# A change to a kernel

A Trainium2 kernel in Tile. Each change is traced through the code before it is run; then its result is given, and at the end why.

## The reference

~~~python
import numpy as np
import jax
import jax.numpy as jnp
def _softmax(x, axis=-1):
    return jax.nn.softmax(x, axis=axis)
def _gelu(x):
    return jax.nn.gelu(x, approximate=True)
def _silu(x):
    return jax.nn.silu(x)
def _sigmoid(x):
    return jax.nn.sigmoid(x)
def _layernorm(x, axis=-1, eps=1e-05):
    m = jnp.mean(x, axis=axis, keepdims=True)
    v = jnp.var(x, axis=axis, keepdims=True)
    return (x - m) / jnp.sqrt(v + eps)
def _scatter_add(tgt, idx, src, axis=0):
    return tgt.at[idx].add(src)
def _segment_sum(src, seg, n):
    return jax.ops.segment_sum(src, seg, n)
kernel_name = 'mk_gnn_preln_d1_gnn_r8_06bf6d'
def setup_inputs(seed: int=0):
    np.random.seed(seed)
    _w = jnp.asarray
    def _rec_inputs():
        import jax
        import jax.numpy as jnp
        _gk = jax.random.key(seed)
        x = -0.0003713 + 1 * jax.random.normal(jax.random.fold_in(_gk, 1), (12500, 256), jnp.float32)
        _s = jax.random.randint(jax.random.fold_in(_gk, 2), (100000,), 0, 12500, jnp.int32)
        _d = jax.random.randint(jax.random.fold_in(_gk, 3), (100000,), 0, 12500, jnp.int32)
        _loop = jnp.arange(12500, dtype=jnp.int32)
        src = jnp.concatenate([_s, _d, _loop])
        dst = jnp.concatenate([_d, _s, _loop])
        _o = jnp.argsort(dst, stable=True)
        src = src[_o]
        dst = dst[_o]
        edge_type_8 = jax.random.randint(jax.random.fold_in(_gk, 12), (212500,), 0, 8, jnp.int32)
        return (x, src, dst, edge_type_8)
    x, src, dst, edge_type_8 = _rec_inputs()
    def _L0_gnn_setup():
        import jax, jax.numpy as jnp
        import numpy as np
        N_NODES = 6250
        N_EDGES = 100000
        IN_FEAT = 256
        OUT_FEAT = 256
        NUM_RELS = 8
        ALPHA = 0.5
        key = jax.random.key(seed)
        k1, k2, k3, k4, k5, k6 = jax.random.split(key, 6)
        x = jax.random.normal(k1, (N_NODES, IN_FEAT), dtype=jnp.float32)
        edge_index = jax.random.randint(k2, (2, N_EDGES), 0, N_NODES, dtype=jnp.int64)
        edge_type = jax.random.randint(k3, (N_EDGES,), 0, NUM_RELS, dtype=jnp.int64)
        gain = float(np.sqrt(2.0))
        lim_w = gain * float(np.sqrt(6.0 / (IN_FEAT + OUT_FEAT)))
        weight = jax.random.uniform(k4, (NUM_RELS, IN_FEAT, OUT_FEAT), dtype=jnp.float32, minval=-lim_w, maxval=lim_w)
        loop_weight = jax.random.uniform(k5, (IN_FEAT, OUT_FEAT), dtype=jnp.float32, minval=-lim_w, maxval=lim_w)
        h_bias = jnp.zeros((OUT_FEAT,), dtype=jnp.float32)
        return {'edge_index': edge_index, 'x': x, 'edge_type': edge_type, 'weight': weight, 'h_bias': h_bias, 'loop_weight': loop_weight}
    _L0_gnn_all = _L0_gnn_setup()
    _L0_gnn_in = {k: v for k, v in _L0_gnn_all.items() if k in ('weight', 'h_bias', 'loop_weight')}
    del _L0_gnn_all
    return {'x': x, 'src': src, 'dst': dst, 'edge_type_8': edge_type_8, 'L0_gnn_weight': _L0_gnn_in['weight'], 'L0_gnn_h_bias': _L0_gnn_in['h_bias'], 'L0_gnn_loop_weight': _L0_gnn_in['loop_weight']}
def reference(x, src, dst, edge_type_8, L0_gnn_weight, L0_gnn_h_bias, L0_gnn_loop_weight):
    import jax
    import jax.numpy as jnp
    def _L0_gnn_ref(edge_index, x, edge_type, weight, h_bias, loop_weight):
        import jax, jax.numpy as jnp
        import numpy as np
        N_NODES = 6250
        N_EDGES = 100000
        IN_FEAT = 256
        OUT_FEAT = 256
        NUM_RELS = 8
        ALPHA = 0.5
        num_nodes = x.shape[0]
        src, dst = (edge_index[0], edge_index[1])
        hx = jnp.einsum('ni,rio->rno', x, weight)
        msg = hx[edge_type, src]
        agg = jax.ops.segment_sum(msg, dst, num_segments=num_nodes)
        node_repr = agg * jnp.asarray(ALPHA, x.dtype) ** 0.5
        node_repr = node_repr + h_bias
        loop_message = x @ loop_weight
        node_repr = node_repr + loop_message * jnp.asarray(1.0 - ALPHA, x.dtype) ** 0.5
        return node_repr
    edge_index = jnp.stack([src, dst])
    h = jnp.maximum(_layernorm(x, axis=-1), 0.0)
    x = x + _L0_gnn_ref(edge_index, h, edge_type_8, L0_gnn_weight, L0_gnn_h_bias, L0_gnn_loop_weight)
    return x
_drawn_inputs = setup_inputs
def setup_inputs(seed=0):
    import zlib
    import numpy as np
    out = dict(_drawn_inputs(seed))
    spreads = {'L0_gnn_h_bias': (0.0, 0.31)}
    factors = {}
    for name, (base, spread) in spreads.items():
        noise = np.random.default_rng([zlib.crc32(name.encode()), seed]).standard_normal(out[name].shape)
        drawn = base * np.exp(spread * noise) if base else spread * noise
        out[name] = jnp.asarray(drawn.astype(out[name].dtype))
    for name, factor in factors.items():
        out[name] = (out[name] * factor).astype(out[name].dtype)
    return out
~~~

## The kernel

This version passes the check below.

~~~python
import dataclasses
from contextlib import ExitStack
import concourse.bass as bass
import concourse.tile as tile
from concourse import mybir
from concourse.masks import make_identity, make_lower_triangular
from concourse._compat import with_exitstack
F32 = mybir.dt.float32
BF16 = mybir.dt.bfloat16
I32 = mybir.dt.int32
AF = mybir.ActivationFunctionType
ALU = mybir.AluOpType
AX = mybir.AxisListType
PSUM = bass.MemoryType.PSUM
DRAM = bass.MemoryType.DRAM
SYNC_DEP = mybir.DependencyInfo(mybir.DependencyClass.Sync, mybir.DependencyReason.DATA)
DVE = mybir.EngineType.DVE
P = 128
EPS = 1e-5
ALPHA = 0.5
XG = 4
WIN = 16
GROUP = 384
SLOTS = 3
RING = GROUP * SLOTS
MSGS = 30
AHEAD = 27
OH_AHEAD = 3
BATCH = 4
NORMS = 3
SPLIT = 6
LATE = 8
PREP = 30
REGS = 16
class Plan:
    def __init__(self, N, E):
        self.NT = NT = -(-E // P)
        self.slack = 6.5 * (E / 4) ** 0.5 / P + 1.0
        self.rate = rate = E / (N * P)
        self.starts = list(range(0, N, GROUP))
        self.ends = self.starts[1:] + [N]
        self.NG = NG = len(self.starts)
        self.last = [min(NT - 1, int((e + 2) * rate + self.slack) + 1) for e in self.ends]
        self.last[-1] = NT - 1
        self.first = [
            max(0, int((s - WIN - 2) * rate - self.slack) - 1) if s else 0 for s in self.starts]
def general_path(tc, x, src, dst, etype, bias, out, h32, w, wl, ident):
    nc = tc.nc
    N, D = x.shape
    E = src.shape[0]
    KC = D // P
    R = w.shape[2] // D
    with tc.tile_pool(name="gd", bufs=1, space=DRAM) as gd, \
            tc.tile_pool(name="gc", bufs=1) as gc, \
            tc.tile_pool(name="gs", bufs=1) as gs, \
            tc.tile_pool(name="gp", bufs=1, space=PSUM) as gp:
        hx = gd.tile([N * R, D], F32, name="hx")
        acc = gd.tile([N + P, D], F32, name="gacc")
        before = gc.tile([P, P], F32, name="before")
        make_lower_triangular(nc, before, val=1.0, diag=False)
        spare = gc.tile([P, 1], F32, name="spare")
        nc.gpsimd.iota(spare, pattern=[[0, 1]], base=N, channel_multiplier=1,
                       allow_small_or_imprecise_dtypes=True)
        bias_bc = gc.tile([P, D], F32, name="bias_bc")
        nc.sync.dma_start(
            bias_bc, bass.AP(tensor=bias.tensor, offset=bias.offset, ap=[[0, P], [1, D]]))
        def at(a, start, n):
            return a[start : start + n] if isinstance(start, int) else a[bass.ds(start, n)]
        def nodes(d0, n):
            hr = gs.tile([P, D], F32, name="g_hr")
            nc.sync.dma_start(hr[:n], at(h32, d0, n))
            xr = gs.tile([P, D], F32, name="g_xr")
            nc.sync.dma_start(xr[:n], at(x, d0, n))
            pt = gp.tile([P, KC, P], F32, name="g_pt")
            for c in range(KC):
                nc.tensor.transpose(pt[:, c, :n], hr[:n, c * P : (c + 1) * P], ident[:n, :n])
            ht = gs.tile([P, KC, P], F32, name="g_ht")
            nc.vector.tensor_copy(ht[:, :, :n], pt[:, :, :n])
            ph = gp.tile([P, D], F32, name="g_ph")
            for c in range(KC):
                nc.tensor.matmul(ph[:n], ht[:, c, :n], wl[:, c, :], start=(c == 0), stop=(c == KC - 1))
            nc.vector.tensor_add(xr[:n], xr[:n], ph[:n])
            nc.vector.tensor_add(xr[:n], xr[:n], bias_bc[:n])
            nc.sync.dma_start(at(acc, d0, n), xr[:n])
            hs = gs.tile([P, R, D], F32, name="g_hs")
            for r in range(R):
                pr = gp.tile([P, D], F32, name="g_pr")
                for c in range(KC):
                    nc.tensor.matmul(
                        pr[:n], ht[:, c, :n], w[:, c, r * D : (r + 1) * D],
                        start=(c == 0), stop=(c == KC - 1))
                nc.vector.tensor_copy(hs[:n, r, :], pr[:n])
            nc.sync.dma_start(
                at(hx.rearrange("(n r) d -> n r d", r=R), d0, n), hs[:n])
        def edges(e0, n):
            column = [[1, n], [1, 1]]
            c = {}
            for name, a in (("s", src), ("d", dst), ("t", etype)):
                i = gs.tile([P, 1], I32, name=f"g_{name}")
                nc.sync.dma_start(i[:n], at(a, e0, n).rearrange("(p q) -> p q", q=1))
                c[name] = gs.tile([P, 1], F32, name=f"g_{name}f")
                nc.vector.tensor_copy(c[name][:n], i[:n])
            row = gs.tile([P, P], I32, name="g_row")
            nc.sync.dma_start(row[:n, :n], at(dst, e0, n).unsqueeze(0).to_broadcast([n, n]))
            same = gs.tile([P, P], F32, name="g_same")
            nc.vector.tensor_copy(same[:n, :n], row[:n, :n])
            nc.vector.tensor_scalar(same[:n, :n], same[:n, :n], c["d"][:n], None, op0=ALU.is_equal)
            earlier = gs.tile([P, P], F32, name="g_earlier")
            nc.vector.tensor_mul(earlier[:n, :n], same[:n, :n], before[:n, :n])
            moved = gs.tile([P, 1], F32, name="g_moved")
            nc.vector.tensor_reduce(moved[:n], earlier[:n, :n], AX.X, ALU.max)
            away = gs.tile([P, 1], F32, name="g_away")
            nc.vector.tensor_sub(away[:n], spare[:n], c["d"][:n])
            nc.vector.tensor_mul(away[:n], away[:n], moved[:n])
            to = gs.tile([P, 1], I32, name="g_to")
            nc.vector.tensor_add(to[:n], away[:n], c["d"][:n])
            of = gs.tile([P, 1], I32, name="g_of")
            nc.vector.scalar_tensor_tensor(
                of[:n], c["s"][:n], float(R), c["t"][:n], op0=ALU.mult, op1=ALU.add)
            m = gs.tile([P, D], F32, name="g_m")
            nc.gpsimd.indirect_dma_start(
                out=m[:n], out_offset=None, in_=hx[:, :],
                in_offset=bass.IndirectOffsetOnAxis(ap=of[:n, 0:1], axis=0))
            ps = gp.tile([P, D], F32, name="g_ps")
            nc.tensor.matmul(ps[:n], same[:n, :n], m[:n], start=True, stop=True)
            ss = gs.tile([P, D], F32, name="g_ss")
            nc.vector.tensor_copy(ss[:n], ps[:n])
            nc.gpsimd.indirect_dma_start(
                out=acc[:, :], out_offset=bass.IndirectOffsetOnAxis(ap=to[:n, 0:1], axis=0),
                in_=ss[:n], in_offset=None, compute_op=ALU.add)
        for body, total in ((nodes, N), (edges, E)):
            if total // P:
                with tc.For_i(0, total // P * P, P) as i:
                    body(i, P)
            if total % P:
                body(total // P * P, total % P)
        nc.sync.dma_start(out, acc[:N])
@with_exitstack
def kernel_body(
    ctx: ExitStack,
    tc: tile.TileContext,
    x: bass.AP,
    src: bass.AP,
    dst: bass.AP,
    etype: bass.AP,
    weight: bass.AP,
    bias: bass.AP,
    loop_weight: bass.AP,
    out: bass.AP,
):
    nc = tc.nc
    N, D = x.shape
    E = src.shape[0]
    R = weight.shape[0]
    KC = D // P
    assert R * WIN == P and KC * R * WIN <= 512
    plan = Plan(N, E)
    NJ = N // P
    NM = NJ * P
    NR = N - NM
    NT = plan.NT
    NTF = E // P
    EL = E - (NT - 1) * P
    NB = -(-NT // P)
    scale = ALPHA**0.5
    loop_scale = (1.0 - ALPHA) ** 0.5
    dram = ctx.enter_context(tc.tile_pool(name="dram", bufs=1, space=DRAM))
    h32 = dram.tile([N, D], F32, name="h32")
    htab = dram.tile([N, 3 * D], BF16, name="htab")
    const = ctx.enter_context(tc.tile_pool(name="const", bufs=1))
    ident = const.tile([P, P], F32, name="ident")
    iota_i = const.tile([P, P], I32, name="iota_i")
    iota_f = const.tile([P, P], F32, name="iota_f")
    iota_b = const.tile([P, P], BF16, name="iota_b")
    eps = const.tile([P, 1], F32, name="eps")
    ones = const.tile([P, 1], F32, name="ones")
    zero = const.tile([P, 1], F32, name="zero")
    bias_t = const.tile([P, KC], F32, name="bias_t")
    w = const.tile([P, KC, R * D], F32, name="w")
    wl = const.tile([P, KC, D], F32, name="wl")
    gidx = const.tile([P, NB * P], I32, name="gidx")
    col = const.tile([P, NB * P], F32, name="col")
    low = const.tile([P, NB], F32, name="low")
    high = const.tile([P, NB], F32, name="high")
    counts = const.tile([P, NB], F32, name="counts")
    flag = const.tile([1, 1], I32, name="flag")
    NK = -(-N // RING)
    wraps = const.tile([P, NK], F32, name="wraps")
    def edges(t):
        return P if t < NTF else EL
    with ExitStack() as main:
        ring = main.enter_context(tc.tile_pool(name="ringp", bufs=1))
        acc = ring.tile([P, KC, R, RING + 2 * WIN], F32, name="acc")
        ep = main.enter_context(tc.tile_pool(name="ep", bufs=2))
        rowp = main.enter_context(tc.tile_pool(name="rowp", bufs=4))
        splitp = main.enter_context(tc.tile_pool(name="splitp", bufs=2))
        small = main.enter_context(tc.tile_pool(name="small", bufs=4))
        msgs = main.enter_context(tc.tile_pool(name="msgs", bufs=MSGS))
        ohs = main.enter_context(tc.tile_pool(name="ohs", bufs=OH_AHEAD + 3))
        dense = main.enter_context(tc.tile_pool(name="dense", bufs=1))
        rows = main.enter_context(tc.tile_pool(name="rows", bufs=3))
        ps_e = main.enter_context(tc.tile_pool(name="ps_e", bufs=4, space=PSUM))
        ps_d = main.enter_context(tc.tile_pool(name="ps_d", bufs=1, space=PSUM))
        msg, oh, offsets, kind = {}, {}, {}, {}
        added, zeroed = {}, {}
        state = {"h32": None, "htab": None}
        def load_indices(b):
            nat = {}
            for name, a, pad in (("s", src, 0), ("d", dst, -1), ("t", etype, 0)):
                n = ep.tile([P, P], I32, name=f"nat_{name}")
                full = min(P, NTF - b * P)
                if full < P:
                    nc.vector.memset(n, pad)
                e0 = b * P * P
                if full:
                    nc.sync.dma_start(
                        n[:full, :], a[e0 : e0 + full * P].rearrange("(p q) -> p q", q=P))
                if full < P and NTF < NT:
                    nc.sync.dma_start(
                        n[full : full + 1, :EL], a[NTF * P : E].rearrange("(p q) -> p q", p=1))
                nat[name] = n
            return nat
        def put(b, cols, dtype_f, to):
            pt = ps_d.tile([P, D], F32, name="ptr")
            nc.tensor.transpose(pt[:, :P], cols, ident)
            nc.vector.tensor_copy(to[:, b * P : (b + 1) * P], pt[:, :P])
        def sources(b, nat):
            sf = ep.tile([P, P], F32, name="sf")
            nc.vector.tensor_copy(sf, nat["s"])
            put(b, sf, I32, gidx)
        def columns(b, nat):
            base = small.tile([P, 1], F32, name="base")
            nc.vector.tensor_scalar(
                base, nat["d"][:, 0:1], low[:, b : b + 1], high[:, b : b + 1], op0=ALU.max, op1=ALU.min)
            rel = ep.tile([P, P], F32, name="rel")
            nc.vector.tensor_scalar(rel, nat["d"], base, None, op0=ALU.subtract)
            ok = ep.tile([P, P], F32, name="ok")
            nc.vector.tensor_scalar(ok, rel, 0.0, None, op0=ALU.is_ge)
            nc.vector.scalar_tensor_tensor(ok, rel, float(WIN), ok, op0=ALU.is_lt, op1=ALU.mult)
            nc.vector.scalar_tensor_tensor(rel, nat["t"], float(WIN), rel, op0=ALU.mult, op1=ALU.add)
            nc.vector.scalar_tensor_tensor(rel, rel, 1.0, ok, op0=ALU.add, op1=ALU.mult)
            nc.vector.tensor_reduce(counts[:, b : b + 1], ok, AX.X, ALU.add)
            put(b, rel, F32, col)
            return base
        def places(b, base):
            wrapped = small.tile([P, NK], F32, name="wrapped")
            nc.vector.tensor_scalar(wrapped, wraps, base, None, op0=ALU.is_lt)
            turns = small.tile([P, 1], F32, name="turns")
            nc.vector.tensor_reduce(turns, wrapped, AX.X, ALU.add)
            pos = small.tile([P, 1], F32, name="pos")
            nc.vector.scalar_tensor_tensor(pos, turns, float(-RING), base, op0=ALU.mult, op1=ALU.add)
            pt = ps_d.tile([P, D], F32, name="ptr")
            nc.tensor.transpose(pt[0:1, :P], pos, ident)
            offs = small.tile([1, P], I32, name="offs")
            nc.vector.tensor_copy(offs, pt[0:1, :P])
            return offs
        place = {}
        def prepare(b):
            got = {}
            return [
                lambda: got.update(load_indices(b)),
                lambda: sources(b, got),
                lambda: got.update(base=columns(b, got)),
                lambda: place.update({b: places(b, got["base"])}),
            ]
        x_main = x[:NM].rearrange("(p j) d -> p j d", p=P)
        h_main = h32[:NM].rearrange("(p j) d -> p j d", p=P)
        t_main = htab[:NM].rearrange("(p j) d -> p j d", p=P)
        groups = [(j, min(XG, NJ - j), P) for j in range(0, NJ, XG)]
        if NR:
            groups.insert(1, (NJ, 1, NR))
        def moments(rows_, n, k, name):
            stats = small.tile([P, BATCH, 6], F32, name=f"{name}stats")
            mv = small.tile([P, BATCH, 2], F32, name=f"{name}mv")
            for j in range(k):
                nc.vector.bn_stats(stats[:n, j, :], rows_[j])
                nc.vector.bn_aggr(mv[:n, j, :], stats[:n, j, :])
            rstd = small.tile([P, BATCH], F32, name=f"{name}rstd")
            nc.scalar.activation(rstd[:n, :k], mv[:n, :k, 1], AF.Sqrt, bias=eps[:n], scale=1.0)
            shift = small.tile([P, BATCH], F32, name=f"{name}shift")
            def after():
                nc.vector.reciprocal(rstd[:n, :k], rstd[:n, :k])
                nc.vector.scalar_tensor_tensor(
                    shift[:n, :k], mv[:n, :k, 0], -1.0, rstd[:n, :k], op0=ALU.mult, op1=ALU.mult)
                for j in range(k):
                    nc.scalar.activation(
                        rows_[j], rows_[j], AF.Relu, bias=shift[:n, j : j + 1], scale=rstd[:n, j : j + 1])
            return after
        xts = {}
        def load_rows(i):
            if i < len(groups):
                j0, nj, n = groups[i]
                xts[i] = rowp.tile([P, XG, D], F32, name="xt")
                if n == P:
                    nc.sync.dma_start(xts[i][:, :nj, :], x_main[:, j0 : j0 + nj, :])
                else:
                    nc.sync.dma_start(xts[i][:n, 0, :], x[NM:])
        def norm_rows(i):
            j0, nj, n = groups[i]
            xt = xts.pop(i)
            after = moments([xt[:n, j, :] for j in range(nj)], n, nj, "n_")
            def rest():
                after()
                if n == P:
                    nc.sync.dma_start(h_main[:, j0 : j0 + nj, :], xt[:, :nj, :])
                else:
                    nc.sync.dma_start(h32[NM:], xt[:n, 0, :])
                load_rows(i + 4)
            return rest
        def load_split(i):
            if i < len(groups):
                j0, nj, n = groups[i]
                xts[i] = rowp.tile([P, XG, D], F32, name="xt")
                if n == P:
                    nc.sync.dma_start(xts[i][:, :nj, :], h_main[:, j0 : j0 + nj, :])
                else:
                    nc.sync.dma_start(xts[i][:n, 0, :], h32[NM:])
        def split_rows(i):
            j0, nj, n = groups[i]
            got = {}
            def parts(k):
                return got["ht"][:n, :nj, k * D : (k + 1) * D]
            def first():
                load_split(i + 2)
                got["xt"] = xts.pop(i)
                got["h"] = got["xt"][:n, :nj, :]
                got["ht"] = splitp.tile([P, XG, 3 * D], BF16, name="ht")
                nc.scalar.activation(parts(0), got["h"], AF.Copy)
            def second():
                nc.vector.tensor_sub(got["h"], got["h"], parts(0))
                nc.scalar.activation(parts(1), got["h"], AF.Copy)
            def third():
                nc.vector.tensor_sub(parts(2), got["h"], parts(1))
                if n == P:
                    nc.sync.dma_start(t_main[:, j0 : j0 + nj, :], got["ht"][:, :nj, :])
                else:
                    nc.sync.dma_start(htab[NM:], got["ht"][:n, 0, :])
            return [first, second, third]
        def gather(t):
            n = edges(t)
            if state["htab"] is not None and t >= state["htab"] + LATE:
                kind[t], table = "split", htab
                msg[t] = msgs.tile([P, 3 * D], BF16, tag="msg", name="msg")
            else:
                late = state["h32"] is not None and t >= state["h32"] + LATE
                kind[t], table = ("h", h32) if late else ("x", x)
                msg[t] = msgs.tile([P, D], F32, tag="msg", name="msg")
            nc.gpsimd.indirect_dma_start(
                out=msg[t][:n], out_offset=None, in_=table[:, :],
                in_offset=bass.IndirectOffsetOnAxis(ap=gidx[:n, t : t + 1], axis=0))
        def onehot(t):
            if kind[t] == "split":
                oh[t] = ohs.tile([P, P], BF16, tag="oh", name="oh")
                nc.vector.tensor_scalar(oh[t], iota_b, col[:, t : t + 1], None, op0=ALU.is_equal)
            else:
                oh[t] = ohs.tile([P, P], F32, tag="oh", name="oh")
                nc.vector.tensor_scalar(oh[t], iota_f, col[:, t : t + 1], None, op0=ALU.is_equal)
        def load_offsets(t0):
            n = min(REGS, NT - t0)
            b, q = divmod(t0, P)
            _, vals = nc.values_load_multi_w_load_instructions(
                place[b][0:1, q : q + n], engines=[DVE], min_val=0, max_val=RING - 1,
                skip_runtime_bounds_check_because="clamped to the ring where it is computed")
            for i, v in enumerate(vals):
                offsets[t0 + i] = v
        def edge_sums(t):
            n = edges(t)
            m, o = msg.pop(t), oh.pop(t)
            K = 3 if kind[t] == "split" else 1
            ps = ps_e.tile([P, KC, R, WIN], F32, name="ps")
            for c in range(KC):
                for k in range(K):
                    nc.tensor.matmul(
                        ps[:, c].rearrange("p r d -> p (r d)"),
                        m[:n, k * D + c * P : k * D + (c + 1) * P], o[:n],
                        start=(k == 0), stop=(k == K - 1))
            return ps
        order = RING + WIN
        def add_sums(t, ps):
            a = acc[:, :, :, bass.ds(offsets.pop(t), WIN)]
            a = dataclasses.replace(a, dep_tracking_offset=order)
            i = nc.vector.tensor_tensor(a, a, ps, op=ALU.add)
            added[t] = i.ins
            for g in range(1, plan.NG):
                if plan.first[g] == t:
                    for k in [k for k in zeroed if k[0] == g or k[1] == "wrap"]:
                        tc.add_manual_dep(
                            i.ins, zeroed.pop(k).name, SYNC_DEP, reason="columns are empty")
        def clear(g, r):
            s0 = plan.starts[g] % RING
            a = acc[:, :, r, s0 : s0 + GROUP]
            i = nc.scalar.activation(a, zero.unsqueeze(2).to_broadcast([P, KC, GROUP]), AF.Copy)
            zeroed[g, r] = i.ins
        def group_work(g):
            d0, nd = plan.starts[g], plan.ends[g] - plan.starts[g]
            s0 = d0 % RING
            first_dep = [True]
            blocks = [(d, min(P, nd - d)) for d in range(0, nd, P)]
            got = {}
            def begin():
                got["self"] = dense.tile([P, KC, GROUP], F32, name="self_t")
                for d, n in blocks:
                    got["h", d] = rows.tile([P, D], F32, name="hr")
                    nc.sync.dma_start(got["h", d][:n], h32[d0 + d : d0 + d + n])
                if s0 or not g:
                    return
                i = nc.vector.tensor_add(
                    acc[:, :, :, 0:WIN], acc[:, :, :, 0:WIN], acc[:, :, :, RING : RING + WIN])
                tc.add_manual_dep(i.ins, added[plan.last[g]].name, SYNC_DEP, reason="sums complete")
                i = nc.vector.memset(acc[:, :, :, RING : RING + WIN], 0.0)
                zeroed[g, "wrap"] = i.ins
            def own(d, n):
                pst = ps_d.tile([P, KC, P], F32, name="pst")
                for c in range(KC):
                    nc.tensor.transpose(
                        pst[:, c, :n], got["h", d][:n, c * P : (c + 1) * P], ident[:n, :n])
                nc.scalar.activation(got["self"][:, :, d : d + n], pst[:, :, :n], AF.Copy)
            def product(r, c, oc):
                if (r, c) == (R, 0):
                    got[oc] = ps_d.tile([P, GROUP], F32, name=f"out{oc}")
                lhs = wl[:, c, oc * P : (oc + 1) * P] if r == R else (
                    w[:, c, r * D + oc * P : r * D + (oc + 1) * P])
                rhs = got["self"][:, c, :nd] if r == R else acc[:, c, r, s0 : s0 + nd]
                i = nc.tensor.matmul(got[oc][:, :nd], lhs, rhs, start=(r == R and c == 0),
                                     stop=(r == R - 1 and c == KC - 1))
                if r < R and first_dep[0]:
                    first_dep[0] = False
                    tc.add_manual_dep(i.ins, added[plan.last[g]].name, SYNC_DEP, reason="sums complete")
                if r < R and c == KC - 1 and oc == KC - 1 and g + SLOTS < plan.NG:
                    clear(g + SLOTS, r)
            def evacuate():
                got["o"] = dense.tile([P, KC, GROUP], F32, name="ot")
                for d, n in blocks:
                    got["x", d] = rows.tile([P, D], F32, name="xr")
                    nc.sync.dma_start(got["x", d][:n], x[d0 + d : d0 + d + n])
                for oc in range(KC):
                    nc.scalar.activation(
                        got["o"][:, oc, :nd], got[oc][:, :nd], AF.Identity, bias=bias_t[:, oc : oc + 1])
            def finish(d, n):
                ptr = ps_d.tile([P, D], F32, name="ptr")
                for oc in range(KC):
                    nc.tensor.transpose(
                        ptr[:n, oc * P : (oc + 1) * P], got["o"][:, oc, d : d + n], ident)
                xr = got["x", d]
                nc.vector.tensor_add(xr[:n], xr[:n], ptr[:n])
                nc.sync.dma_start(out[d0 + d : d0 + d + n], xr[:n])
            work = [(0.0, begin)]
            for d, n in blocks:
                work.append((0.3, lambda d=d, n=n: own(d, n)))
            for r in [R, *range(R)]:
                for c in range(KC):
                    for oc in range(KC):
                        work.append((1.2 * nd / 512, lambda r=r, c=c, oc=oc: product(r, c, oc)))
            work.append((0.2, evacuate))
            for d, n in blocks:
                work.append((0.3, lambda d=d, n=n: finish(d, n)))
            return work
        with tc.manual_schedule():
            load = prepare(0)
            load[0]()
            for i in range(4):
                load_rows(i)
            make_identity(nc, ident)
            nc.gpsimd.iota(iota_i, pattern=[[1, P]], base=1, channel_multiplier=0)
            tid = small.tile([P, NB], I32, name="tid")
            nc.gpsimd.iota(tid, pattern=[[P, NB]], base=0, channel_multiplier=1)
            for k in range(NK):
                nc.gpsimd.memset(wraps[:, k : k + 1], (k + 1) * RING - 0.5)
            nc.vector.memset(eps, EPS)
            nc.vector.memset(ones, 1.0)
            nc.vector.memset(zero, 0.0)
            load[1]()
            for t in range(min(AHEAD, NT)):
                gather(t)
            for bound, sign in ((low, -1.0), (high, 1.0)):
                whole = small.tile([P, NB], I32, name="whole")
                f = small.tile([P, NB], F32, name="bound_f")
                nc.vector.tensor_scalar(
                    f, tid, 1.0 / plan.rate, sign * plan.slack / plan.rate, op0=ALU.mult, op1=ALU.add)
                nc.vector.tensor_scalar(
                    whole, f, 0.0, float(max(0, N - WIN)), op0=ALU.max, op1=ALU.min)
                nc.vector.tensor_copy(bound, whole)
            load[2]()
            nc.vector.tensor_copy(iota_f, iota_i)
            nc.vector.tensor_copy(iota_b, iota_i)
            load[3]()
            for r in range(R):
                nc.vector.memset(acc[:, :, r, RING:], 0.0)
                for g in range(min(2, plan.NG)):
                    clear(g, r)
            background = []
            done = {"norm": 0}
            def load_weights():
                nc.sync.dma_start(bias_t, bias.rearrange("(c p) -> p c", p=P))
                for c in range(KC):
                    nc.sync.dma_start(
                        w[:, c, :].rearrange("p (r o) -> p r o", r=R),
                        weight[:, c * P : (c + 1) * P, :].rearrange("r p o -> p r o"))
                    nc.sync.dma_start(wl[:, c, :], loop_weight[c * P : (c + 1) * P, :])
            def scale_weights(c):
                nc.scalar.mul(w[:, c, :], w[:, c, :], scale)
                nc.scalar.mul(wl[:, c, :], wl[:, c, :], loop_scale)
            def norms_end(t):
                state["h32"] = t + AHEAD
                load_weights()
                load_split(0)
                load_split(1)
                background.append((t + 12, lambda: [scale_weights(c) for c in range(KC)]))
                if plan.NG > 2:
                    background.append((t + 2, lambda: [clear(2, r) for r in range(R)]))
                at = t + 4
                for i in range(len(groups)):
                    for k, f in enumerate(split_rows(i)):
                        background.append((at + 2 * k, f))
                    at += SPLIT
                background.append((at, lambda: state.update(htab=at + AHEAD)))
                background.sort(key=lambda a: a[0])
            def blocks_ahead(t):
                if (t + AHEAD + PREP) % P == 0 and t + AHEAD + PREP < NT:
                    for k, f in enumerate(prepare((t + AHEAD + PREP) // P)):
                        background.append((t + 5 * k, f))
                    background.sort(key=lambda a: a[0])
            def batch(t):
                ts = [t + i for i in range(BATCH) if kind.get(t + i) == "x"]
                runs = [[i for i in ts if edges(i) == P], [i for i in ts if edges(i) < P]]
                return [moments([msg[i][: edges(i), :] for i in run], edges(run[0]), len(run), "e_")
                        for run in runs if run]
            queue = []
            next_group = 0
            load_offsets(0)
            ready = [f for f in batch(0)]
            for f in ready:
                f()
            for t in range(min(OH_AHEAD, NT)):
                onehot(t)
            for t in range(NT):
                if t + AHEAD < NT:
                    gather(t + AHEAD)
                blocks_ahead(t)
                if t % BATCH == 0:
                    after = []
                    if done["norm"] < len(groups):
                        k = min(len(groups), done["norm"] + (NORMS if NT > 400 else 20))
                        for i in range(done["norm"], k):
                            after.append(norm_rows(i))
                            if i % 2:
                                for f in after:
                                    f()
                                after = []
                        for f in after:
                            f()
                        done["norm"] = k
                        if k == len(groups):
                            norms_end(t)
                    for f in batch(t + BATCH):
                        f()
                if t + OH_AHEAD < NT:
                    onehot(t + OH_AHEAD)
                if t % REGS == 0 and t + REGS < NT:
                    load_offsets(t + REGS)
                ps = edge_sums(t)
                while background and background[0][0] <= t:
                    background.pop(0)[1]()
                if queue:
                    until = queue[-1][0]
                    total = sum(c for _, c, _ in queue)
                    budget = total / max(1, until - t) + 1e-9
                    while queue and (budget > 0 or t >= until):
                        _, c, f = queue.pop(0)
                        budget -= c
                        f()
                add_sums(t, ps)
                while next_group < plan.NG and plan.last[next_group] == t:
                    g = next_group
                    while background and g == 0 and NT <= 400:
                        background.pop(0)[1]()
                    after = plan.first[g + SLOTS] - 1 if g + SLOTS < plan.NG else NT - 1
                    for c, f in group_work(g):
                        queue.append((min(after, t + int((plan.ends[g] - plan.starts[g]) * plan.rate)), c, f))
                    next_group += 1
            while background:
                background.pop(0)[1]()
            while queue:
                queue.pop(0)[2]()
            count = small.tile([P, 1], F32, name="count")
            nc.vector.tensor_reduce(count, counts, AX.X, ALU.add)
            pc = ps_d.tile([P, D], F32, name="ptr")
            nc.tensor.matmul(pc[0:1, 0:1], count, ones, start=True, stop=True)
            nc.vector.tensor_scalar(flag, pc[0:1, 0:1], float(E), None, op0=ALU.not_equal)
    general = nc.values_load(flag[0:1, 0:1], min_val=0, max_val=1)
    with tc.If(general):
        general_path(tc, x, src, dst, etype, bias, out, h32, w, wl, ident)
_INS = ['x', 'src', 'dst', 'edge_type_8', 'L0_gnn_weight', 'L0_gnn_h_bias', 'L0_gnn_loop_weight']
def kernel(**inputs):
    import numpy as _np
    import concourse.bacc as _bacc
    import concourse.tile as _tile
    from concourse import mybir as _mybir
    from concourse.bass_utils import run_bass_kernel_spmd as _run
    nc = _bacc.Bacc("TRN2", target_bir_lowering=False, num_devices=1)
    arrays, args = {}, []
    for name in _INS:
        a = _np.ascontiguousarray(inputs[name])
        arrays[f"in_{name}_dram"] = a
        args.append(nc.dram_tensor(f"in_{name}_dram", a.shape, _mybir.dt.from_np(a.dtype), kind="ExternalInput").ap())
    shape = tuple(inputs["x"].shape)
    args.append(nc.dram_tensor("out_0_dram", shape, _mybir.dt.float32, kind="ExternalOutput").ap())
    with _tile.TileContext(nc) as tc:
        kernel_body(tc, *args)
    r = _run(nc, [arrays], core_ids=[0])
    return r.results[0]["out_0_dram"]
~~~

## The check

Each version is built for the chip and then run in the instruction-level simulator with its race detector on. The run must end, and the outputs must be finite and agree with the reference within bounds. A version can fail by a data race, a semaphore race, a deadlock, NaN or inf, wrong values, a read of memory that it has not written, or a refusal by the build. The simulator fills memory that was never written with NaN and refuses most reads of bytes that still belong to an earlier tile. Tile gives a tile its slot at its first write; tiles of one tag take their slots in the order in which the code first writes them, while other ready work may be reordered; a deadlock over slots is found when the kernel is built.

## Change 1, to the kernel above

~~~diff
--- before.py
+++ after.py
@@ -20,8 +20,9 @@
 ALPHA = 0.5
 XG = 4
 WIN = 16
-GROUP = 384
-SLOTS = 3
+GROUP = 128
+SLOTS = 6
+CLEARED = 3
 RING = GROUP * SLOTS
 MSGS = 30
 AHEAD = 27
@@ -35,15 +36,18 @@
 class Plan:
     def __init__(self, N, E):
         self.NT = NT = -(-E // P)
-        self.slack = 6.5 * (E / 4) ** 0.5 / P + 1.0
+        slack = 6.5 * (E / 4) ** 0.5 / P + 1.0
         self.rate = rate = E / (N * P)
+        self.low = [(1 / rate, -slack / rate), (1.1 / rate, -(2.0 + 0.1 * E / P) / rate)]
+        self.high = [(1 / rate, slack / rate)]
         self.starts = list(range(0, N, GROUP))
         self.ends = self.starts[1:] + [N]
         self.NG = NG = len(self.starts)
-        self.last = [min(NT - 1, int((e + 2) * rate + self.slack) + 1) for e in self.ends]
+        self.last = [
+            min([NT - 1, *(int((e + 2 - b) / a) + 1 for a, b in self.low)]) for e in self.ends]
         self.last[-1] = NT - 1
-        self.first = [
-            max(0, int((s - WIN - 2) * rate - self.slack) - 1) if s else 0 for s in self.starts]
+        a, b = self.high[0]
+        self.first = [max(0, int((s - WIN - 2 - b) / a) - 1) if s else 0 for s in self.starts]
 def general_path(tc, x, src, dst, etype, bias, out, h32, w, wl, ident):
     nc = tc.nc
     N, D = x.shape
@@ -175,7 +179,7 @@
     eps = const.tile([P, 1], F32, name="eps")
     ones = const.tile([P, 1], F32, name="ones")
     zero = const.tile([P, 1], F32, name="zero")
-    bias_t = const.tile([P, KC], F32, name="bias_t")
+    bias_bc = const.tile([P, D], F32, name="bias_bc")
     w = const.tile([P, KC, R * D], F32, name="w")
     wl = const.tile([P, KC, D], F32, name="wl")
     gidx = const.tile([P, NB * P], I32, name="gidx")
@@ -197,10 +201,11 @@
         small = main.enter_context(tc.tile_pool(name="small", bufs=4))
         msgs = main.enter_context(tc.tile_pool(name="msgs", bufs=MSGS))
         ohs = main.enter_context(tc.tile_pool(name="ohs", bufs=OH_AHEAD + 3))
-        dense = main.enter_context(tc.tile_pool(name="dense", bufs=1))
+        dense = main.enter_context(tc.tile_pool(name="dense", bufs=2))
         rows = main.enter_context(tc.tile_pool(name="rows", bufs=3))
         ps_e = main.enter_context(tc.tile_pool(name="ps_e", bufs=4, space=PSUM))
         ps_d = main.enter_context(tc.tile_pool(name="ps_d", bufs=1, space=PSUM))
+        ps_o = main.enter_context(tc.tile_pool(name="ps_o", bufs=2, space=PSUM))
         msg, oh, offsets, kind = {}, {}, {}, {}
         added, zeroed = {}, {}
         state = {"h32": None, "htab": None}
@@ -383,77 +388,66 @@
             added[t] = i.ins
             for g in range(1, plan.NG):
                 if plan.first[g] == t:
+                    assert not plan.first[g] or (g, "slot") in zeroed
                     for k in [k for k in zeroed if k[0] == g or k[1] == "wrap"]:
                         tc.add_manual_dep(
                             i.ins, zeroed.pop(k).name, SYNC_DEP, reason="columns are empty")
-        def clear(g, r):
+        def clear(g):
             s0 = plan.starts[g] % RING
-            a = acc[:, :, r, s0 : s0 + GROUP]
-            i = nc.scalar.activation(a, zero.unsqueeze(2).to_broadcast([P, KC, GROUP]), AF.Copy)
-            zeroed[g, r] = i.ins
+            a = acc[:, :, :, s0 : s0 + GROUP].rearrange("p c r d -> p (c r) d")
+            i = nc.scalar.activation(a, zero.unsqueeze(2).to_broadcast([P, KC * R, GROUP]), AF.Copy)
+            zeroed[g, "slot"] = i.ins
+        got = {}
+        def group_ahead(g):
+            d0, n = plan.starts[g], plan.ends[g] - plan.starts[g]
+            def begin():
+                got["h", g] = rows.tile([P, D], F32, name="hr")
+                nc.sync.dma_start(got["h", g][:n], h32[d0 : d0 + n])
+                got["x", g] = rows.tile([P, D], F32, name="xr")
+                nc.sync.dma_start(got["x", g][:n], x[d0 : d0 + n])
+            def own():
+                pst = ps_d.tile([P, KC, P], F32, name="pst")
+                for c in range(KC):
+                    nc.tensor.transpose(
+                        pst[:, c, :n], got["h", g][:n, c * P : (c + 1) * P], ident[:n, :n])
+                got["self", g] = dense.tile([P, KC, GROUP], F32, name="self_t")
+                nc.scalar.activation(got["self", g][:, :, :n], pst[:, :, :n], AF.Copy)
+                xr = got["x", g]
+                nc.vector.tensor_add(xr[:n], xr[:n], bias_bc[:n])
+            return [(0.0, begin), (0.4, own)]
         def group_work(g):
-            d0, nd = plan.starts[g], plan.ends[g] - plan.starts[g]
+            d0, n = plan.starts[g], plan.ends[g] - plan.starts[g]
             s0 = d0 % RING
             first_dep = [True]
-            blocks = [(d, min(P, nd - d)) for d in range(0, nd, P)]
-            got = {}
-            def begin():
-                got["self"] = dense.tile([P, KC, GROUP], F32, name="self_t")
-                for d, n in blocks:
-                    got["h", d] = rows.tile([P, D], F32, name="hr")
-                    nc.sync.dma_start(got["h", d][:n], h32[d0 + d : d0 + d + n])
-                if s0 or not g:
-                    return
+            def wrap():
                 i = nc.vector.tensor_add(
                     acc[:, :, :, 0:WIN], acc[:, :, :, 0:WIN], acc[:, :, :, RING : RING + WIN])
                 tc.add_manual_dep(i.ins, added[plan.last[g]].name, SYNC_DEP, reason="sums complete")
                 i = nc.vector.memset(acc[:, :, :, RING : RING + WIN], 0.0)
                 zeroed[g, "wrap"] = i.ins
-            def own(d, n):
-                pst = ps_d.tile([P, KC, P], F32, name="pst")
-                for c in range(KC):
-                    nc.tensor.transpose(
-                        pst[:, c, :n], got["h", d][:n, c * P : (c + 1) * P], ident[:n, :n])
-                nc.scalar.activation(got["self"][:, :, d : d + n], pst[:, :, :n], AF.Copy)
-            def product(r, c, oc):
+            def product(r, c):
                 if (r, c) == (R, 0):
-                    got[oc] = ps_d.tile([P, GROUP], F32, name=f"out{oc}")
-                lhs = wl[:, c, oc * P : (oc + 1) * P] if r == R else (
-                    w[:, c, r * D + oc * P : r * D + (oc + 1) * P])
-                rhs = got["self"][:, c, :nd] if r == R else acc[:, c, r, s0 : s0 + nd]
-                i = nc.tensor.matmul(got[oc][:, :nd], lhs, rhs, start=(r == R and c == 0),
+                    got["out", g] = ps_o.tile([P, D], F32, name="po")
+                if r == R:
+                    lhs, rhs = got["self", g][:, c, :n], wl[:, c, :]
+                else:
+                    lhs, rhs = acc[:, c, r, s0 : s0 + n], w[:, c, r * D : (r + 1) * D]
+                i = nc.tensor.matmul(got["out", g][:n], lhs, rhs, start=(r == R and c == 0),
                                      stop=(r == R - 1 and c == KC - 1))
                 if r < R and first_dep[0]:
                     first_dep[0] = False
                     tc.add_manual_dep(i.ins, added[plan.last[g]].name, SYNC_DEP, reason="sums complete")
-                if r < R and c == KC - 1 and oc == KC - 1 and g + SLOTS < plan.NG:
-                    clear(g + SLOTS, r)
-            def evacuate():
-                got["o"] = dense.tile([P, KC, GROUP], F32, name="ot")
-                for d, n in blocks:
-                    got["x", d] = rows.tile([P, D], F32, name="xr")
-                    nc.sync.dma_start(got["x", d][:n], x[d0 + d : d0 + d + n])
-                for oc in range(KC):
-                    nc.scalar.activation(
-                        got["o"][:, oc, :nd], got[oc][:, :nd], AF.Identity, bias=bias_t[:, oc : oc + 1])
-            def finish(d, n):
-                ptr = ps_d.tile([P, D], F32, name="ptr")
-                for oc in range(KC):
-                    nc.tensor.transpose(
-                        ptr[:n, oc * P : (oc + 1) * P], got["o"][:, oc, d : d + n], ident)
-                xr = got["x", d]
-                nc.vector.tensor_add(xr[:n], xr[:n], ptr[:n])
-                nc.sync.dma_start(out[d0 + d : d0 + d + n], xr[:n])
-            work = [(0.0, begin)]
-            for d, n in blocks:
-                work.append((0.3, lambda d=d, n=n: own(d, n)))
+            def finish():
+                xr = got.pop(("x", g))
+                nc.vector.tensor_add(xr[:n], xr[:n], got["out", g][:n])
+                nc.sync.dma_start(out[d0 : d0 + n], xr[:n])
+                if g + SLOTS < plan.NG:
+                    clear(g + SLOTS)
+            work = [(0.0, wrap)] if s0 == 0 and g else []
             for r in [R, *range(R)]:
                 for c in range(KC):
-                    for oc in range(KC):
-                        work.append((1.2 * nd / 512, lambda r=r, c=c, oc=oc: product(r, c, oc)))
-            work.append((0.2, evacuate))
-            for d, n in blocks:
-                work.append((0.3, lambda d=d, n=n: finish(d, n)))
+                    work.append((0.55, lambda r=r, c=c: product(r, c)))
+            work.append((0.0, finish))
             return work
         with tc.manual_schedule():
             load = prepare(0)
@@ -472,11 +466,14 @@
             load[1]()
             for t in range(min(AHEAD, NT)):
                 gather(t)
-            for bound, sign in ((low, -1.0), (high, 1.0)):
+            for bound, lines in ((low, plan.low), (high, plan.high)):
                 whole = small.tile([P, NB], I32, name="whole")
                 f = small.tile([P, NB], F32, name="bound_f")
-                nc.vector.tensor_scalar(
-                    f, tid, 1.0 / plan.rate, sign * plan.slack / plan.rate, op0=ALU.mult, op1=ALU.add)
+                nc.vector.tensor_scalar(f, tid, *lines[0], op0=ALU.mult, op1=ALU.add)
+                for a, b in lines[1:]:
+                    other = small.tile([P, NB], F32, name="bound_o")
+                    nc.vector.tensor_scalar(other, tid, a, b, op0=ALU.mult, op1=ALU.add)
+                    nc.vector.tensor_max(f, f, other)
                 nc.vector.tensor_scalar(
                     whole, f, 0.0, float(max(0, N - WIN)), op0=ALU.max, op1=ALU.min)
                 nc.vector.tensor_copy(bound, whole)
@@ -484,14 +481,15 @@
             nc.vector.tensor_copy(iota_f, iota_i)
             nc.vector.tensor_copy(iota_b, iota_i)
             load[3]()
-            for r in range(R):
-                nc.vector.memset(acc[:, :, r, RING:], 0.0)
-                for g in range(min(2, plan.NG)):
-                    clear(g, r)
-            background = []
+            nc.vector.memset(acc[:, :, :, RING:].rearrange("p c r d -> p (c r) d"), 0.0)
+            for g in range(min(CLEARED, plan.NG)):
+                clear(g)
+            background = [(4 * (g - CLEARED), lambda g=g: clear(g))
+                          for g in range(CLEARED, min(SLOTS, plan.NG))]
             done = {"norm": 0}
             def load_weights():
-                nc.sync.dma_start(bias_t, bias.rearrange("(c p) -> p c", p=P))
+                nc.sync.dma_start(
+                    bias_bc, bass.AP(tensor=bias.tensor, offset=bias.offset, ap=[[0, P], [1, D]]))
                 for c in range(KC):
                     nc.sync.dma_start(
                         w[:, c, :].rearrange("p (r o) -> p r o", r=R),
@@ -506,8 +504,6 @@
                 load_split(0)
                 load_split(1)
                 background.append((t + 12, lambda: [scale_weights(c) for c in range(KC)]))
-                if plan.NG > 2:
-                    background.append((t + 2, lambda: [clear(2, r) for r in range(R)]))
                 at = t + 4
                 for i in range(len(groups)):
                     for k, f in enumerate(split_rows(i)):
@@ -561,22 +557,27 @@
                 ps = edge_sums(t)
                 while background and background[0][0] <= t:
                     background.pop(0)[1]()
-                if queue:
-                    until = queue[-1][0]
-                    total = sum(c for _, c, _ in queue)
-                    budget = total / max(1, until - t) + 1e-9
-                    while queue and (budget > 0 or t >= until):
-                        _, c, f = queue.pop(0)
-                        budget -= c
-                        f()
+                budget = total = 0.0
+                for until, c, _ in queue:
+                    total += c
+                    budget = max(budget, total / max(1, until - t) + 1e-9)
+                while queue and (budget > 0 or t >= queue[0][0]):
+                    _, c, f = queue.pop(0)
+                    budget -= c
+                    f()
                 add_sums(t, ps)
-                while next_group < plan.NG and plan.last[next_group] == t:
+                while (next_group < plan.NG and plan.last[next_group] <= t
+                       and done["norm"] == len(groups)):
                     g = next_group
-                    while background and g == 0 and NT <= 400:
+                    while background and NT <= 400:
                         background.pop(0)[1]()
                     after = plan.first[g + SLOTS] - 1 if g + SLOTS < plan.NG else NT - 1
-                    for c, f in group_work(g):
-                        queue.append((min(after, t + int((plan.ends[g] - plan.starts[g]) * plan.rate)), c, f))
+                    work = [] if g else group_ahead(0)
+                    work += group_work(g)
+                    if g + 1 < plan.NG:
+                        work[-8:-8] = group_ahead(g + 1)
+                    for c, f in work:
+                        queue.append((min(after, t + int(GROUP * plan.rate)), c, f))
                     next_group += 1
             while background:
                 background.pop(0)[1]()
~~~

### Trace

1. The hunks, in order.
 - Constants: GROUP 384→128, SLOTS 3→6, CLEARED=3 is new; RING becomes 768.
 - Plan: the low bound is now the max of two lines, the high bound one line; `last` and `first` are derived from them.
 - `bias_t` [P,KC] becomes `bias_bc` [P,D].
 - Pools: dense bufs 1→2; ps_o (2 banks) is new; tags out0, out1 and ot go.
 - `add_sums` gains an assert; `clear(g)` empties a whole slot in one ACT write.
 - Group work: split into `group_ahead` (hr, xr, pst, self_t, bias) and `group_work` (wrap, products with acc as stationary operand, finish).
 - Prologue: bounds from the lines, one memset of the pad, three clears, three more in the background.
 - `norms_end`: the clear of group 2 goes.
 - Main loop: a running-prefix budget; groups start when `plan.last[next_group] <= t` and the norms are done.

2. Sizes. N=12500, E=212500, so NT=1661, EL=20, rate=0.1328125 and slack=6.5·230.5/128+1=12.70. NG=98, the last group having 84 nodes.

3. Space. acc per partition was 16·1184·4=75776 bytes and is 16·800·4=51200. dense goes from 6144 to 2048 and `bias_bc` is 1024, so SBUF use falls. PSUM: ps_e 4 banks, ps_d has ptr and pst, 2, and ps_o 2: exactly 8. Each tile is at most 256 fp32, within a bank.

4. Do the two low lines still bound safely? At t=1660 the second gives about (1660−2)/rate, and the lines cross near t=1553. The clamp uses the same lines as `last`: int((e+2−b)/a)+1. An edge outside its window would only lower `counts` and raise `flag`, which sends the work to the general path. In the tail 0.1·u+2 tiles stands far above the spread (u=10: 384 edges against about 35), so the fast path stays in use.

5. Ring reuse: is group g finished before g+6 enters its slot? last[0]=int(17.27+12.70)+1=30; first[6]=int(99.61−12.70)−1=85. For a middle g, last is about 17g+30 and first[g+6] about 17g+85. The gap is 55 tiles, so the slot is free in time if the queue keeps its deadline of t+17.

6. Clears and the assert. first[1]=0, first[2]=17, first[3]=34, first[4]=51, first[5]=68. Groups 0 to 2 are cleared in the prologue; 3, 4 and 5 at t=0, 4 and 8. `(g, "slot")` is present at each. Group 0 has no dep of its own, but at t=0 `first[1] == t` makes the add wait on clear(1), and ScalarE is strict FIFO according to the Trainium skill's PSUM page, so that wait covers clear(0) ahead of it. The pad memset covers columns 768 to 799, which include the tracked offset 784.

7. Wrap: group 6 folds columns 768–783 into 0–15 after `added[plan.last[6]]` (t=132) and then zeroes them. The next window that spills there is not before first[12]=187, and its add takes the "wrap" key at an earlier `first`. `product` at r=0 follows the fold by tracked overlap on acc. Ordered.

8. Operands. `lhs` is acc [128,n] and `rhs` is w [128,256]; out is [n,256] in one bank, as lhsT.T @ rhs needs. start is at (R,0), stop at (7,1), and ps_o holds one group per bank, so nothing clears another group's bits. `finish` reads one PSUM input with one SBUF input on VectorE, which is allowed. `clear` writes [P,16,128] from a broadcast zero.

9. Moved reads: who writes what before group 0 reads? h32 is stored by `norm_rows`. `bias_bc`, w and wl are DMA'd in `load_weights`, called by `norms_end`. w and wl are also altered in place by `scale_weights`, queued as `background.append((t + 12, ...))`. Is that ahead of the first product?

10. When does `norms_end` run? NJ=97 gives 25 groups of rows, plus the 84-row remainder: 26. Three are done every 4 tiles: 3 at t=0, 24 at t=28, 26 at t=32. So `norms_end(32)` loads the weights at t=32 and puts scaling at t=44.

11. When does group 0 start? last[0]=30, and the new condition also asks for `done["norm"] == len(groups)`, true at t=32. So the end of iteration 32 queues group 0 with until=min(84, 32+17)=49. The drain `while background and NT <= 400` is skipped, NT being 1661.

12. Iteration 33: total cost is 0.4+18·0.55+0.4=10.7, budget 10.7/16=0.67. `begin` costs 0, `own` leaves 0.27, and product(R,0) is issued. It reads wl as loaded, without loop_scale. Over iterations 34 to 43 at least one product per iteration follows, since any positive budget issues one while products are at the head: (R,1), then r=0 upward. At t=44 the background pops `scale_weights` before the queue. Thus at least 11 of the 18 products come earlier in the code than the scaling.

13. Can dependency tracking rescue that order? Tile records accesses in the order traced: load, matmul reads, then `nc.scalar.mul(w[:, c, :], ...)`. The scale write becomes a write after those reads and is held behind them. That is race free and fixes the raw weights as what the early products use. Nothing in `product` itself applies the factor. In the old kernel last[0]=int(386·rate+12.7)+1=64 or so, past t=44, so this case did not arise.

14. Size of the error: rows 0 to 127 get the loop term and the early relations' sums multiplied by 1 instead of sqrt(0.5)=0.707, a factor of 1.41. The uniform weights reach 0.153 over 256 features, so a message is of order one and a node sums about 17 of them. The error is of order one in those rows, and finite. Group 1 starts at last[1]=47, after t=44, so it is right.

15. Remaining places. rows has 3 slots; hr and xr of g and g+1 take two. `work[-8:-8]` puts `own(g+1)` before the products of g+1. self_t and ps_o with two slots alternate. The final `while queue` empties the last group. Nothing there blocks.

16. Weighing: the build, the slots and the ordering appear sound, while the scaling traced after group 0's products is certain on every schedule. The forecast is wrong values in the first 128 rows of the output, with no earlier race or refusal.

Verdict before the run: it gives wrong values (chance of passing: 4 in 100).

### Result

The version gave wrong values.

~~~text
output 0 (12500, 256): relative error 3.420e-02 (under 2e-2 is asked for); farthest at (77, 176): -15.910478591918945 for -9.87460994720459
~~~

## Trying a fix

Steps 12 to 14 found this. The farthest element, (77, 176), lies in group 0, whose first products use unscaled `w` and `wl`; 128 such rows of 12500 fit 3.420e-02 overall. The repair can trace `scale_weights` before iteration 33's queue; moving it to `t + 1` keeps the early start.

~~~diff
--- before.py
+++ after.py
@@ -504,5 +504,5 @@
                 load_split(0)
                 load_split(1)
-                background.append((t + 12, lambda: [scale_weights(c) for c in range(KC)]))
+                background.append((t + 1, lambda: [scale_weights(c) for c in range(KC)]))
                 at = t + 4
                 for i in range(len(groups)):
~~~

`norms_end(32)` now queues the scaling for t=33, and the loop pops the background before the group queue, so every product reads scaled weights by tracked order. ScalarE may wait there for the weight DMAs, but those depend on none of its later work, so no cycle arises. No tile or slot is added. A race or small error hidden behind the first fault is the remaining risk, and it looks slight. Chance of passing: 91 in 100.

The patched version passed the check.

The run confirms that tracing the scaling at t=33, ahead of group 0's queue, gives right values; the version was not run on a chip. The patch cures the fault and keeps the early start. It gives up eleven tiles of distance between the weight DMAs and the scaling, so ScalarE may wait there. The loop condition that starts groups could instead wait for the scaling. Smaller NT was not run.

## Why change 1 failed

The traced order of a read and a later in-place write of the same bytes decides the value: Tile holds `nc.scalar.mul` behind products traced earlier, so those use raw weights and no race appears. A full run of the budget gives 14 of 18 products before the scaling. Before the change `last[0]` was 64, past t=44, which alone kept the `t + 12` line safe. A chip would compute the same wrong product, since the code's traced order fixes it.

The trace in hindsight. Steps 10 to 13 decided it, and they hold. Step 12's "at least 11 of the 18" is a true lower bound; by the recount the early products are both loop products and relations 0 to 5. Step 14 gives a factor of 1.41 on the affected terms, while the ratio at the farthest element is about 1.61: the unaffected terms (`x`, the bias and the relations scaled in time) together have the opposite sign there and cancel part of the sum. The patched version keeps the ring, wrap, clear and PSUM lines that steps 5 to 8 closed, which supports them in the simulator.

To carry over. When a change makes work start earlier or shrinks its groups, list every in-place preparation of its operands scheduled by a fixed tile offset, and run the loop to see that it is traced before the first read; Tile keeps the traced order of a read and a later write of the same bytes, so a read traced too early gives wrong values and no race.
